# A change to a kernel

A Trainium2 kernel in raw Bass. Each change is traced through the code before it is run; then its result is given, and at the end why.

## The inputs

From the reference program:

~~~python
kernel_name = 'mk_hybrid_d1_jaxref_r8_850f54'
~~~

The reference program's inputs, by name, type and shape:

~~~text
L0_attn_a_x: float32 [2, 1024, 128]
L0_attn_a_norm_w: float32 [128]
L0_attn_a_in_w: float32 [512, 128]
L0_attn_a_in_b: float32 [512]
L0_attn_a_dwa_k: float32 [256, 1, 4]
L0_attn_a_dwa_b: float32 [256]
L0_attn_a_A: float32 [256, 16]
L0_attn_a_Bm: float32 [16, 256]
L0_attn_a_sym_k: float32 [256, 1, 9]
L0_attn_a_sym_b: float32 [256]
L0_attn_a_pw_w: float32 [256, 256]
L0_attn_a_pw_b: float32 [256]
L0_attn_a_ha_w: float32 [128, 256]
L0_attn_a_ha_b: float32 [128]
L0_attn_a_hb_w: float32 [128, 256]
L0_attn_a_hb_b: float32 [128]
L0_attn_a_fuse_w: float32 [256, 256]
L0_attn_a_fuse_b: float32 [256]
L0_attn_a_out_w: float32 [128, 256]
L0_attn_a_out_b: float32 [128]
L0_attn_b_qkv_w: float32 [384, 128]
L0_attn_b_qkv_b: float32 [384]
L0_attn_b_out_w: float32 [128, 128]
L0_attn_b_out_b: float32 [128]
L0_ffn_fast_b: float32 [16, 16]
L0_ffn_w_fc: float32 [512, 128]
L0_ffn_w_proj: float32 [128, 512]
L0_ffn_u: float32 [512, 16]
L0_ffn_v: float32 [16, 128]
L0_ffn_gate: float32 []
~~~

## The kernel

This version passes the check below. Parts that the changes do not touch are left out, as marked.

~~~python
import itertools
from contextlib import ExitStack
import concourse.bass as bass
from concourse import mybir
F32 = mybir.dt.float32
F32R = mybir.dt.float32r
ALU = mybir.AluOpType
ACT = mybir.ActivationFunctionType
AX = mybir.AxisListType
P = 128
B, L, D = 2, 1024, 128
NT = B * L // P
BT = L // P
CH = 512
NCH = B * L // CH
TC = CH // P
DI = 2 * D
KC = DI // P
DS = 16
DC = 4
KS = 9
PAD = 4
LP = L + 2 * PAD
HID = 512
KH = HID // P
RANK = 16
H, HD = 16, 8
QH = 4
GQ = H // QH
NQ = B * GQ
PARTS = 2
RJ = 2
HALF = 64
SHIFT_ROW = HALF - PARTS
NBUF = 3
NV = 2
VW = 32
VPAD = 16
VB = VPAD + VW
EPS_LN, EPS_RMS = 1e-5, 1e-6
SCALE = float(HD) ** -0.5
# ... lines 42 to 45 left out
O_BANK = 2
MBANKS = ((4, 5), (6, 7))
HT = QH * TC
# ... lines 49 to 73 left out
    return exps, turned_max, units, turned_o
E_EXP, E_TURN_MAX, M_UNIT, M_TURN_O = plan()
PROJECT_AT = (2, 3)
# ... lines 77 to 92 stand in the diff
    return EBANKS[slot % len(EBANKS)]
def m_banks(slot):
    return MBANKS[slot % 2]
def build(nc, ins, out):
# ... lines 97 to 99 left out
    with ctx:
        def sb(name, shape, dt=F32):
            return ctx.enter_context(nc.sbuf_tensor(name, shape, dt))
        def sem(name):
            return ctx.enter_context(nc.semaphore(name))
# ... lines 105 to 109 left out
        bm_n = sb("bm_n", [DS, DI])
        pw_n = sb("pw_n", [P, KC, DI])
        a_n = sb("a_n", [P, KC, DS])
        kdwa = sb("kdwa", [P, KC, DC])
        ksym = sb("ksym", [P, KC, KS])
# ... lines 115 to 118 left out
        u_n = sb("u_n", [P, KH, RANK])
        v_n = sb("v_n", [RANK, D])
        fb_n = sb("fb_n", [RANK, RANK])
        gate_n = sb("gate_n", [RANK, 1])
        vec_n = sb("vec_n", [NVEC, P])
# ... lines 124 to 126 left out
        ident = sb("ident", [P, P])
        vcol = sb("vcol", [P, NVEC])
        in_T = sb("in_T", [P, 4, D])
        hh_T = sb("hh_T", [P, 4, P])
        fu_T = sb("fu_T", [P, 2, DI])
        ob_T = sb("ob_T", [P, ROW_B + NVEC])
        vec_p = sb("vec_p", [NVEC, P])
        att_T = sb("att_T", [P, 4, P])
        u_T = sb("u_T", [RANK, HID])
        wp_T = sb("wp_T", [P, KH, D])
        fc_T = sb("fc_T", [P, HID])
# ... lines 138 to 144 stand in the diff
        v2 = sb("v2", [P, KC])
        v3 = sb("v3", [P, 1])
        w1 = sb("w1", [P, 1])
        cb = sb("cb", [P, KC])
        tern_fc = sb("tern_fc", [P, KH, D])
        tern_lo = sb("tern_lo", [P, HID])
        tern_pr = sb("tern_pr", [P, HID])
# ... lines 152 to 154 left out
        xr = sb("xr", [P, NT, D])
        h = sb("h", [P, NT, D])
        hT = sb("hT", [P, B * L])
        gate = sb("gate", [P, B, KC, L])
        val = sb("val", [P, B, KC, LP])
        acc = sb("acc", [P, B, KC, L])
        us = sb("us", [P, B, LP])
        st = sb("st", [P, 4, NT, 6])
        mv = sb("mv", [P, 4, NT, 2])
        small = sb("small", [P, 4, 8, NT])
        xr_c = sb("xr_c", [P, NT])
# ... lines 166 to 177 left out
        o_rc = sb("o_rc", [P, TC, QH, 2])
        attn = sb("attn", [P, NQ, HD, QH * BT])
        relu = gate_f[:, 0:NR * CH].rearrange("p (i c) -> p i c", i=NR)
# ... lines 181 to 188 stand in the diff
        ps = [ctx.enter_context(nc.psum_tensor(f"ps{i}", [P, 2 * CH], F32)) for i in range(4)]
        def bank(i):
# ... lines 191 to 198 stand in the diff
        s_w_in, s_w_taps, s_w_mix, s_vec = sem("s_w_in"), sem("s_w_taps"), sem("s_w_mix"), sem("s_vec")
        s_w_tern, s_w_ffn, s_w_att = sem("s_w_tern"), sem("s_w_ffn"), sem("s_w_att")
        ident_zero, ident_ready, pads_ready = sem("ident_zero"), sem("ident_ready"), sem("pads_ready")
# ... lines 202 to 215 stand in the diff
        qk_in = [sem(f"qk_in{r}") for r in range(NBUF)]
        shift_in, v4_ready = sem("shift_in"), sem("v4_ready")
        e_mm, e_read, pv_mm = sem("e_mm"), sem("e_read"), sem("pv_mm")
# ... lines 219 to 223 left out
        out_dst = out.rearrange("b (i p) d -> p (b i) d", p=P)
        vectors = [(at, v.rearrange("(m p) -> m p", p=P)) for at, v in (
# ... lines 226 to 240 stand in the diff
                sp.dma_start(dst, src).then_inc(s_w_taps, 16)
            sp.dma_start(wfc_n[:, :, :], wfc_d.rearrange("(m p) d -> p m d", p=P)).then_inc(s_w_tern, 16)
            sp.dma_start(wpr_n[:, :], wproj_d).then_inc(s_w_tern, 16)
            for dst, src in ((pw_n[:, :, :], pw_w.rearrange("(k p) c -> p k c", p=P)), (hb_n[:, :], hb_w),
                             (ha_n[:, :], ha_w), (fu_n[:, :, :], fuse_w.rearrange("(k p) c -> p k c", p=P)),
                             (ow_n[:, :], out_w), (bm_n[:, :], Bm_d)):
                sp.dma_start(dst, src).then_inc(s_w_mix, 16)
            sp.dma_start(u_n[:, :, :], u_d.rearrange("(m p) r -> p m r", p=P)).then_inc(s_w_ffn, 16)
# ... lines 249 to 261 stand in the diff
                    sp.wait_ge(wide_read, WIDE_QK + 2 * c + w + 1)
                    for i in range(PARTS):
                        sp.dma_start(scr[i, :, :, :].rearrange("x j t -> (x j) t"),
# ... lines 265 to 321 left out
        def _(pool):
# ... lines 323 to 326 left out
            for w in range(3):
                src = qkv_w.rearrange("(h w d) e -> w h d e", w=3, d=HD)[w]
# ... lines 329 to 331 left out
            pool.dma_start(ob_bc[:, :], out_b.rearrange("(a d) -> a d", a=1).broadcast_to([P, D])).then_inc(s_w_att, 16)
            src = qkv_b.rearrange("(a h w d) -> w a h d", a=1, w=3, d=HD)[2].broadcast_to([P, H, HD])
            pool.dma_start(bv_bc[:, :].rearrange("p (h d) -> p h d", d=HD), src).then_inc(s_w_att, 16)
# ... lines 335 to 344 stand in the diff
            for i in range(NT):
                pool.tensor_scalar(xr[:, i, :], x[:, i, :], xr_c[:, i:i + 1], small[:, 0, 6, i:i + 1],
                                   ALU.mult, ALU.add).then_inc(xr_step, 1)
            pool.wait_ge(s_w_att, 16 * 7)
# ... lines 349 to 360 stand in the diff
            pool.wait_ge(v4_zero, NV)
            for r in range(NBUF):
# ... lines 363 to 390 left out
                if n + 1 < NQ:
                    split_shift(2 * n + 2)
# ... lines 393 to 400 stand in the diff
                c = i % NCH
                act.wait_ge(turn_mm, i + 1)
                act.activation(hT[:, c * CH:(c + 1) * CH], bank(i % 2), ACT.Copy).then_inc(turned, 1)
            def ev(k, dst, src, func=ACT.Copy, **kw):
                act.wait_ge(setup_mm, k)
# ... lines 406 to 416 stand in the diff
                for at, (q, m) in enumerate(IN_ORDER):
                    i = WIDE_IN + b * len(IN_ORDER) + at
                    act.wait_ge(wide_mm, i + 1)
                    src, bias = bank(2 + i % 4), vcol[:, IN_B + m:IN_B + m + 1]
                    if m < KC:
                        act.activation(gate[:, b, m, q * CH:(q + 1) * CH], src, ACT.Sigmoid,
                                       bias=bias).then_inc(wide_read, 1)
# ... lines 424 to 454 stand in the diff
            for w in range(2):
                act.wait_ge(setup_mm, 6)
# ... lines 457 to 493 stand in the diff
            def first_parts(c):
                for w in range(2):
# ... lines 496 to 501 left out
            def rectify(c, wide0, sq0):
                for m in range(KH):
# ... lines 504 to 506 left out
                        act.wait_ge(sq_ready, sq0 + n - NR + 1)
                    act.activation(relu[:, n % NR, :], bank(2 + i % 4), ACT.Relu).then_inc(wide_read, 1)
# ... lines 509 to 516 stand in the diff
            rectify(1, WIDE_F1, 0)
            turn_copy(TURN_F1 + 3)
            stds(2, 0)
# ... lines 520 to 576 left out
        def _(dve):
            steps = [0]
            def settled(ins):
                steps[0] += 1
                ins.then_inc(dve_step, 1)
                dve.wait_ge(dve_step, steps[0])
# ... lines 583 to 597 left out
            def norm(f, c):
                lo, hi = TC * c, TC * (c + 1)
                dve.wait_ge(std_ready, VAR0[f] + c + 1)
                settled(dve.reciprocal(small[:, f, 2, lo:hi], small[:, f, 1, lo:hi]))
                settled(dve.scalar_tensor_tensor(out=small[:, f, 3, lo:hi], in0=mv[:, f, lo:hi, 0], scalar=-1.0,
                                                 in1=small[:, f, 2, lo:hi], op0=ALU.mult, op1=ALU.mult))
                for i in range(lo, hi):
                    ins = dve.tensor_scalar(h[:, i, :], x[:, i, :], small[:, f, 2, i:i + 1],
# ... lines 606 to 644 stand in the diff
                              apply_absolute_value=True).then_inc(dve_step, 1)
            steps[0] += 1
# ... lines 647 to 662 left out
            dve.wait_ge(dve_step, steps[0])
            dve.tensor_tensor(tern_fc[:, :, :].rearrange("p m d -> p (m d)"),
# ... lines 665 to 713 stand in the diff
                    dve.wait_ge(wide_read, i + 1)
                    if c >= 2 and m == 0:
# ... lines 716 to 721 left out
            def qkv_out(c):
# ... lines 723 to 730 left out
                dve.tensor_tensor(v_tok[:, tiles, :], bank(6 + TOK_V[c] % 2).rearrange("p (i d) -> p i d", d=D),
                                  bv_bc[:, :].unsqueeze(1).broadcast_to([P, TC, D]), ALU.add).then_inc(tok_read, 1)
# ... lines 733 to 747 stand in the diff
            for c in range(NCH):
                if c + 1 < NCH:
# ... lines 750 to 811 left out
                    squares(c + 1, WIDE_F2, TOK_F2)
                take_tokens(TOK_F2, c)
# ... lines 814 to 825 stand in the diff
                for t in range(TC):
                    mm = pe.transpose(bank(i % 2)[:, t * P:(t + 1) * P], src(t), ident[:, :])
                mm.then_inc(turn_mm, 1)
            def turn_h(f, i):
                c = i % NCH
                pe.wait_ge(xn_ready, f * NCH + c + 1)
                turn(i, lambda t: h[:, TC * c + t, :])
            def wide(i, pairs):
                if i >= 4:
                    pe.wait_ge(wide_read, i - 3)
                for k, (w, a) in enumerate(pairs):
                    mm = pe.matmul(bank(2 + i % 4), w, a, start=(k == 0), stop=(k == len(pairs) - 1))
                mm.then_inc(wide_mm, 1)
            def tokens(i, pairs):
                if i >= 2:
                    pe.wait_ge(tok_read, i - 1)
                for t in range(TC):
                    group = pairs(t)
                    for k, (a, w) in enumerate(group):
# ... lines 845 to 865 stand in the diff
                    turn_h(0, TURN_MIX + 2 * b + q)
                for at, (q, m) in enumerate(IN_ORDER):
# ... lines 868 to 876 stand in the diff
                    at = (2 * i + k) * P
                    mm = pe.transpose(bank(2)[:, at:at + P], src[:, k * P:(k + 1) * P], ident[:, :])
            mm.then_inc(setup_mm, 1)
            for a in range(2):
                for o in range(KC):
                    at = a * DI + o * P
                    mm = pe.transpose(bank(3)[:, at:at + P], fu_n[:, o, a * P:(a + 1) * P], ident[:, :])
            mm.then_inc(setup_mm, 1)
            for k in range(KC):
                pe.transpose(bank(4)[:, k * P:(k + 1) * P], ow_n[:, k * P:(k + 1) * P], ident[:, :])
                at = 2 * P + k * DS
                pe.transpose(bank(4)[:, at:at + DS], bm_n[:, k * P:(k + 1) * P], ident[0:DS, 0:DS])
            pe.wait_ge(vec_turned, 1)
            pe.transpose(bank(4)[:, ROW_B:ROW_B + NVEC], vec_p[:, :], ident[0:NVEC, 0:NVEC]).then_inc(setup_mm, 1)
            pe.wait_ge(s_w_att, 16 * 7)
# ... lines 892 to 968 stand in the diff
                    wide(wide0 + KH * c + m, [(fc_T[:, m * P:(m + 1) * P], hT[:, c * CH:(c + 1) * CH])])
            def proj(c, sq0, tok):
# ... lines 971 to 973 left out
            def qk(c):
                pe.wait_ge(turned, TURN_QKV + c + 1)
                for w in range(2):
# ... lines 977 to 983 stand in the diff
            turn_h(1, TURN_F1 + 3)
            fc(2, TURN_F1, WIDE_F1)
# ... lines 986 to 1128 left out
~~~

## The check

Each version is built for the chip and then run in the instruction-level simulator with its race detector on. The run must end, and the outputs must be finite and agree with the reference within bounds. A version can fail by a data race, a semaphore race, a deadlock, NaN or inf, wrong values, a read of memory that it has not written, or a refusal by the build. The simulator fills memory that was never written with NaN and refuses most reads of bytes that still belong to an earlier tile.

## Change 1, to the kernel above

~~~diff
--- before.py
+++ after.py
@@ -77,16 +77,20 @@
 SHIFT = 16 * PARTS * 2
 LOADS = 16 * 3 * PARTS * 2
 STORED = 16 * 2 * PARTS
-IN_B, SYM_B, DWA_B, PW_B, HA_B, HB_B, FU_B, NORM, BQ, BK = 0, 4, 6, 8, 10, 11, 12, 14, 15, 16
-NVEC = 17
+IN_B, SYM_B, DWA_B, PW_B, HA_B, HB_B, FU_B, NORM, BQ, BK, SYM_X = 0, 4, 6, 8, 10, 11, 12, 14, 15, 16, 17
+QD = P // 4
+NVEC = SYM_X + 4
 ROW_B = 2 * P + KC * DS
 TURN_MIX, TURN_F1, TURN_QKV, TURN_F2 = (NCH * i for i in range(4))
 TOK_MIX, TOK_F1, TOK_V, TOK_AO, TOK_F2 = [0, 1, 2, 3], [4, 5, 7, 9], [6, 8, 10, 11], [12, 13, 14, 15], [16, 17, 18, 19]
-VAR0 = (0, 1, 1 + NCH, 1 + 2 * NCH)
+VAR0 = (0, 2, 2 + NCH, 2 + 2 * NCH)
 WIDE_IN = 0
 IN_ORDER = [(0, 2), (0, 3), (1, 2), (1, 3), (0, 0), (0, 1), (1, 0), (1, 1)]
 WIDE_Y = WIDE_IN + 4 * NCH
 WIDE_F1 = WIDE_Y + KC * NCH
+WBX_READY, CB_READY, WP_READY = 16, 19, 21
+Y_BANKS = (2, 3, 4, 5, 6, 7, 0, 1)
+CONV_BANKS = (0, 1, 6, 7)
 WIDE_QK = WIDE_F1 + KH * NCH
 WIDE_F2 = WIDE_QK + 2 * NCH
 def e_bank(slot):
@@ -138,7 +142,9 @@
         z_s = sb("z_s", [RANK, HID])
         xy = sb("xy", [P, DI + DS])
         y1rep = sb("y1rep", [P, P])
-        wb_T = sb("wb_T", [P, KC, DI])
+        wb_T = sb("wb_T", [P, DI])
+        norm_col = sb("norm_col", [P, 1])
+        eye_q = sb("eye_q", [P, QD])
         g_T = sb("g_T", [P, DI])
         ua = sb("ua", [P, KC, P])
         v1 = sb("v1", [DS, 1])
@@ -181,8 +187,12 @@
         attn_f = attn[:, :, :, :].rearrange("p n d w -> p (n d w)")
         qk_s = [attn_f[:, 0:2 * PARTS * CH], gate_f[:, NR * CH:(NR + 2 * PARTS) * CH]]
         qk_s = [b.rearrange("p (w i c) -> p w i c", w=2, i=PARTS) for b in qk_s]
-        u_rows = h[:, :, :].rearrange("p i d -> p (i d)").rearrange("p (b l) -> p b l", b=B)
-        tap_bufs = [attn_f[:, i * CH:(i + 1) * CH] for i in range(4)]
+        wbx_T = attn_f[:, 0:4 * DI].rearrange("p (r o) -> p r o", r=4)
+        xy_x = attn_f[:, 4 * DI:4 * DI + 4 * P].rearrange("p (r c i) -> p r c i", r=4, c=NCH)
+        at = 4 * DI + 4 * P
+        diag = attn_f[:, at:at + KS * QD].rearrange("p (j i) -> p j i", j=KS)
+        u_q = us[:, :, :].rearrange("p b l -> p (b l)")[:, 0:CH]
+        mixed_q = [acc[:, r // 2, 1, r % 2 * CH:(r % 2 + 1) * CH] for r in range(4)]
         mx = sb("mx", [P, 2, HT])
         nm = sb("nm", [HT, P])
         nm_s = sb("nm_s", [HT, PARTS, P])
@@ -191,8 +201,6 @@
             return ps[i // 2][:, i % 2 * CH:(i % 2 + 1) * CH]
         def pair(i):
             return ps[i // 2][:, :]
-        def tap_buf(j):
-            return tap_bufs[(j - 1) % 4]
         q_scr = nc.dram_tensor("q_scr", [PARTS, B, 2, 2 * GQ * HD, RJ, CH], F32, kind="Internal").ap()
         k_scr = nc.dram_tensor("k_scr", [PARTS, B, 2 * GQ * HD, RJ, 2, CH], F32, kind="Internal").ap()
         s_x = [sem(f"s_x{c}") for c in range(NCH)]
@@ -202,14 +210,14 @@
         vec_turned, consts_ready, v4_zero, v4_ones = sem("vec_turned"), sem("consts_ready"), sem("v4_zero"), sem("v4_ones")
         dve_step, rc_ready, xr_step = sem("dve_step"), sem("rc_ready"), sem("xr_step")
         setup_mm, setup_ev, tern_ready, ua_ready = sem("setup_mm"), sem("setup_ev"), sem("tern_ready"), sem("ua_ready")
-        us_in = [sem(f"us_in{b}") for b in range(B)]
+        s_norm, diag_ready = sem("s_norm"), sem("diag_ready")
         var_ready, std_ready, xn_ready = sem("var_ready"), sem("std_ready"), sem("xn_ready")
         xr_coef, xr_ready = sem("xr_coef"), sem("xr_ready")
         turn_mm, turned = sem("turn_mm"), sem("turned")
         wide_mm, wide_read = sem("wide_mm"), sem("wide_read")
         tok_mm, tok_read = sem("tok_mm"), sem("tok_read")
         u_mm, u_read, conv_done, silu_done = sem("u_mm"), sem("u_read"), sem("conv_done"), sem("silu_done")
-        tap_ready, tap_added = sem("tap_ready"), sem("tap_added")
+        taps_mm, taps_silu = sem("taps_mm"), sem("taps_silu")
         sq_ready = sem("sq_ready")
         part0_ready = sem("part0_ready")
         scr_done = [sem(f"scr_done{i}") for i in range(2)]
@@ -226,15 +234,12 @@
             (IN_B, in_b), (SYM_B, sym_b), (DWA_B, dwa_b), (PW_B, pw_b), (HA_B, ha_b), (HB_B, hb_b), (FU_B, fuse_b),
             (NORM, norm_w))]
         q_k_biases = [(at, qkv_b.rearrange("(a h w d) -> w a h d", a=1, w=3, d=HD)[w]) for at, w in ((BQ, 0), (BK, 1))]
+        sym_x = sym_b.rearrange("(k r i) -> k r i", k=KC, r=4)[KC - 1].unsqueeze(1).broadcast_to([4, NCH, QD])
         block = ctx.enter_context(nc.Block())
         @block.sync
         def _(sp):
             for c in range(NCH):
                 sp.dma_start(x[:, TC * c:TC * c + TC, :], x_src[:, TC * c:TC * c + TC, :]).then_inc(s_x[c], 16)
-            for at, v in vectors[5:]:
-                sp.dma_start(vec_n[at:at + v.shape[0], :], v).then_inc(s_vec, 16)
-            for at, v in q_k_biases:
-                sp.dma_start(vec_n[at:at + 1, :].rearrange("a (h d) -> a h d", d=HD), v).then_inc(s_vec, 16)
             for dst, src in ((ksym[:, :, :], sym_k.rearrange("(k p) o t -> p k (o t)", p=P)),
                              (a_n[:, :, :], A_d.rearrange("(k p) s -> p k s", p=P)),
                              (kdwa[:, :, :], dwa_k.rearrange("(k p) o t -> p k (o t)", p=P))):
@@ -249,13 +254,6 @@
             sp.dma_start(v_n[:, :], v_d).then_inc(s_w_ffn, 16)
             sp.dma_start(fb_n[:, :], fb_d).then_inc(s_w_ffn, 16)
             sp.dma_start(gate_n[:, :], gate_d.broadcast_to([RANK, 1])).then_inc(s_w_ffn, 16)
-            sp.wait_ge(pads_ready, 5)
-            for b in range(B):
-                sp.wait_ge(u_read, 2 * (b + 1))
-                for t in range(DC):
-                    at = PAD + 1 - t
-                    sp.dma_start(us[32 * t:32 * t + 32, b, at:at + L],
-                                 u_rows[32 * t:32 * t + 32, b, :]).then_inc(us_in[b], 16)
             def store_parts(c):
                 b, half = divmod(c, 2)
                 for w, scr in ((0, q_scr[:, b, half, :, :, :]), (1, k_scr[:, b, :, :, half, :])):
@@ -335,10 +333,9 @@
             edges = val[:, :, :, :].rearrange("p b k l -> p (b k) l")
             pool.memset(edges[:, :, 0:PAD], 0.0).then_inc(pads_ready, 1)
             pool.memset(edges[:, :, PAD + L:LP], 0.0).then_inc(pads_ready, 1)
-            pool.memset(us[:, :, :], 0.0).then_inc(pads_ready, 1)
             pool.memset(ua[:, :, :], 0.0).then_inc(pads_ready, 1)
             pool.memset(y1rep[:, :], 0.0).then_inc(pads_ready, 1)
-            pool.wait_ge(s_vec, 16 * 10)
+            pool.wait_ge(s_vec, 16 * 11)
             pool.tensor_copy(vec_p[:, :].rearrange("n (a x j) -> n a j x", a=2, j=RJ),
                              vec_n[:, :].rearrange("n (a j x) -> n a j x", a=2, j=RJ)).then_inc(vec_turned, 1)
             pool.wait_ge(xr_coef, 2)
@@ -349,12 +346,6 @@
             for i in range(NT):
                 pool.wait_ge(xr_step, i + 1)
                 pool.tensor_tensor(xr[:, i, :], xr[:, i, :], ob_bc[:, :], ALU.add).then_inc(xr_ready, 1)
-            for j in range(1, KS):
-                pool.wait_ge(tap_ready, j + 1)
-                if j > 1:
-                    pool.wait_ge(tap_added, j - 1)
-                dst = acc[:, B - 1, KC - 1, CH:L]
-                pool.tensor_tensor(dst, dst, tap_buf(j), ALU.add).then_inc(tap_added, 1)
             pool.wait_ge(tok_read, TOK_MIX[-1] + 1)
             for r in range(NV):
                 pool.memset(v4[r][:, :, :, :], 0.0).then_inc(v4_zero, 1)
@@ -393,8 +384,12 @@
         @block.scalar
         def _(act):
             act.dma_start(in_n[:, :, :], in_w.rearrange("(m p) d -> p m d", p=P)).then_inc(s_w_in, 16)
-            for at, v in vectors[:5]:
+            act.dma_start(norm_col[:, :], norm_w.rearrange("(p a) -> p a", a=1)).then_inc(s_norm, 16)
+            for at, v in vectors:
                 act.dma_start(vec_n[at:at + v.shape[0], :], v).then_inc(s_vec, 16)
+            for at, v in q_k_biases:
+                act.dma_start(vec_n[at:at + 1, :].rearrange("a (h d) -> a h d", d=HD), v).then_inc(s_vec, 16)
+            act.dma_start(vec_n[SYM_X:SYM_X + 4, :].rearrange("r (c i) -> r c i", c=NCH), sym_x).then_inc(s_vec, 16)
             def root(f, lo, hi, k=0):
                 act.activation(small[:, f, k + 1, lo:hi], small[:, f, k, lo:hi], ACT.Sqrt).then_inc(std_ready, 1)
             def turn_copy(i):
@@ -406,11 +401,16 @@
                 act.activation(dst, src, func, **kw).then_inc(setup_ev, 1)
             def flat(w):
                 return w[:, :, :].rearrange("p m o -> p (m o)")
-            act.wait_ge(var_ready, 1)
-            act.activation(small[:, 0, 2:4, :], small[:, 0, 0:2, :], ACT.Sqrt).then_inc(std_ready, 1)
-            ev(1, vcol[:, :], bank(0)[:, 0:NVEC])
-            act.wait_ge(setup_ev, 1)
-            ev(2, flat(in_T), bank(1), ACT.Identity, scale=vcol[:, NORM:NORM + 1])
+            def first_std(b):
+                act.wait_ge(var_ready, b + 1)
+                tiles = slice(BT * b, BT * (b + 1))
+                act.activation(small[:, 0, 2:4, tiles], small[:, 0, 0:2, tiles], ACT.Sqrt).then_inc(std_ready, 1)
+            act.wait_ge(s_norm, 16)
+            ev(1, flat(in_T), bank(1), ACT.Identity, scale=norm_col[:, 0:1])
+            first_std(0)
+            ev(2, vcol[:, :], bank(0)[:, 0:NVEC])
+            first_std(1)
+            act.wait_ge(setup_ev, 2)
             for b in range(B):
                 for q in range(2):
                     turn_copy(TURN_MIX + 2 * b + q)
@@ -424,31 +424,9 @@
                     else:
                         act.activation(val[:, b, m - KC, PAD + q * CH:PAD + (q + 1) * CH], src, ACT.Identity,
                                        bias=bias).then_inc(wide_read, 1)
-            def causal_out(b):
-                for q in range(2):
-                    act.wait_ge(u_mm, 2 * b + q + 1)
-                    act.activation(u_rows[:, b, q * CH:(q + 1) * CH], bank(6 + q), ACT.Copy).then_inc(u_read, 1)
-            def tap(j):
-                k, src = KC - 1, val[:, B - 1, KC - 1, j + CH:j + L]
-                if j == 0:
-                    act.activation(acc[:, B - 1, k, CH:L], src, ACT.Identity, scale=ksym[:, k, 0:1],
-                                   bias=vcol[:, SYM_B + k:SYM_B + k + 1]).then_inc(tap_ready, 1)
-                else:
-                    if j > 4:
-                        act.wait_ge(tap_added, j - 4)
-                    act.activation(tap_buf(j), src, ACT.Identity, scale=ksym[:, k, j:j + 1]).then_inc(tap_ready, 1)
             def silu(b):
-                for k in range(KC):
-                    if (b, k) == (B - 1, KC - 1):
-                        act.wait_ge(tap_added, KS - 1)
-                        act.wait_ge(conv_done, 2 * KC * B - 1)
-                    else:
-                        act.wait_ge(conv_done, 2 * (KC * b + k + 1))
-                    act.activation(acc[:, b, k, :], acc[:, b, k, :], ACT.Silu).then_inc(silu_done, 1)
-            act.wait_ge(pads_ready, 5)
-            act.wait_ge(s_w_taps, 16 * 3)
-            act.wait_ge(wide_read, WIDE_IN + 8 * B)
-            causal_out(0)
+                act.wait_ge(conv_done, 2 * (b + 1))
+                act.activation(acc[:, b, 0, :], acc[:, b, 0, :], ACT.Silu).then_inc(silu_done, 1)
             ev(3, flat(hh_T), bank(2))
             ev(4, flat(fu_T), bank(3))
             ev(5, ob_T[:, :], bank(4)[:, 0:ROW_B + NVEC])
@@ -457,37 +435,40 @@
                 act.activation(att_T[:, w, :].rearrange("p (a x j) -> p a j x", a=2, j=RJ),
                                bank(5)[:, w * P:(w + 1) * P].rearrange("p (a j x) -> p a j x", a=2, j=RJ), ACT.Copy)
             ev(6, flat(att_T)[:, 2 * P:4 * P], bank(5)[:, 2 * P:4 * P])
-            tap(0)
-            tap(1)
-            causal_out(1)
-            tap(2)
-            ev(7, u_T[:, :], bank(6)[0:RANK, :])
-            ev(8, flat(wp_T), bank(7))
+            for r in range(4):
+                act.wait_ge(taps_mm, 1)
+                act.activation(mixed_q[r], bank(CONV_BANKS[r]), ACT.Silu,
+                               bias=vcol[:, SYM_X + r:SYM_X + r + 1]).then_inc(taps_silu, 1)
             silu(0)
-            tap(3)
-            ev(9, xy[:, :], bank(0)[:, 0:DI + DS])
-            ev(10, z_s[:, :], bank(1)[0:RANK, :], ACT.Identity, scale=gate_n[:, 0:1])
-            ev(11, v1[:, :], bank(4)[0:DS, 0:1])
-            act.wait_ge(setup_ev, 9)
+            ev(7, xy[:, :], bank(3)[:, 0:DI + DS])
+            act.wait_ge(setup_ev, 7)
+            act.activation(xy_x, xy[:, P:DI].rearrange("p (r i) -> p r i", r=4).unsqueeze(2).broadcast_to(
+                [P, 4, NCH, QD]), ACT.Copy)
             for t in range(DC):
                 ins = act.activation(y1rep[:, 32 * t:32 * t + DS], xy[:, DI:DI + DS], ACT.Copy)
             ins.then_inc(setup_ev, 1)
-            ev(12, flat(wb_T), bank(2))
-            ev(13, g_T[:, :], bank(3)[:, 0:DI])
-            tap(4)
-            tap(5)
-            tap(6)
-            ev(14, fc_T[:, :], bank(6))
-            ev(15, v2[:, :], bank(0)[:, 0:KC])
-            tap(7)
-            ev(16, w1[:, :], bank(1)[:, 0:1], ACT.Identity, bias=vcol[:, HB_B:HB_B + 1])
-            ev(17, v3[:, :], bank(7)[:, 0:1], ACT.Identity, bias=vcol[:, HA_B:HA_B + 1])
-            tap(8)
+            ev(8, v1[:, :], bank(4)[0:DS, 0:1])
+            ev(9, w1[:, :], bank(4)[:, 1:2], ACT.Identity, bias=vcol[:, HB_B:HB_B + 1])
+            ev(10, u_T[:, :], bank(5)[0:RANK, :])
+            act.wait_ge(u_mm, 1)
+            act.activation(u_q, bank(2), ACT.Copy).then_inc(u_read, 1)
+            ev(11, z_s[:, :], bank(4)[0:RANK, :], ACT.Identity, scale=gate_n[:, 0:1])
+            ev(12, v2[:, :], bank(5)[:, 0:KC])
+            act.wait_ge(setup_mm, 13)
+            act.activation(wb_T[:, :], bank(6)[:, 0:DI], ACT.Copy)
+            act.activation(g_T[:, :], bank(6)[:, DI:2 * DI], ACT.Copy).then_inc(setup_ev, 1)
+            for i in range(2):
+                act.wait_ge(setup_mm, 14)
+                act.activation(wbx_T[:, 2 * i:2 * i + 2, :].rearrange("p r o -> p (r o)"), bank(i),
+                               ACT.Copy).then_inc(setup_ev, 1)
+            silu(1)
+            ev(15, v3[:, :], bank(7)[:, 0:1], ACT.Identity, bias=vcol[:, HA_B:HA_B + 1])
             for o in range(KC):
-                act.wait_ge(setup_mm, 18)
-                act.activation(cb[:, o:o + 1], bank(0)[:, o:o + 1], ACT.Identity,
+                act.wait_ge(setup_mm, 16)
+                act.activation(cb[:, o:o + 1], bank(7)[:, 4 + o:5 + o], ACT.Identity,
                                bias=vcol[:, FU_B + o:FU_B + o + 1]).then_inc(setup_ev, 1)
-            silu(1)
+            ev(17, flat(wp_T), bank(2))
+            ev(18, fc_T[:, :], bank(3))
             def stds(f, c):
                 act.wait_ge(var_ready, VAR0[f] + c + 1)
                 root(f, TC * c, TC * (c + 1))
@@ -509,8 +490,8 @@
             stds(1, 0)
             stds(1, 1)
             turn_copy(TURN_F1)
+            stds(1, 2)
             turn_copy(TURN_F1 + 1)
-            stds(1, 2)
             rectify(0, WIDE_F1, 0)
             turn_copy(TURN_F1 + 2)
             stds(1, 3)
@@ -606,39 +587,97 @@
                                             small[:, f, 3, i:i + 1], ALU.mult, ALU.add)
                     if i == hi - 1:
                         ins.then_inc(xn_ready, 1)
-            for c in range(NCH):
+            def x_stats(c):
                 dve.wait_ge(s_x[c], 16)
                 for i in range(TC * c, TC * (c + 1)):
                     dve.bn_stats(st[:, 0, i, :], x[:, i, :]).then_inc(dve_step, 1)
-            steps[0] += NT
-            for i in range(NT):
-                dve.wait_ge(dve_step, steps[0] - NT + i + 1)
-                dve.bn_aggr(mv[:, 0, i, :], st[:, 0, i, :]).then_inc(dve_step, 1)
-            steps[0] += NT
-            dve.wait_ge(dve_step, steps[0])
-            settled(dve.tensor_scalar(small[:, 0, 0, :], mv[:, 0, :, 1], EPS_LN, None, ALU.add))
-            dve.scalar_tensor_tensor(out=small[:, 0, 1, :], in0=small[:, 0, 0, :], scalar=EPS_RMS,
-                                     in1=mv[:, 0, :, 1], op0=ALU.mult, op1=ALU.add).then_inc(var_ready, 1)
-            dve.wait_ge(std_ready, 1)
-            settled(dve.reciprocal(small[:, 0, 4:6, :], small[:, 0, 2:4, :]))
-            settled(dve.scalar_tensor_tensor(out=small[:, 0, 7, :], in0=mv[:, 0, :, 0], scalar=-1.0,
-                                             in1=small[:, 0, 5, :], op0=ALU.mult, op1=ALU.mult))
-            for c in range(NCH):
+                steps[0] += TC
+            def x_vars(b):
+                lo, hi = BT * b, BT * (b + 1)
+                dve.wait_ge(dve_step, steps[0])
+                for i in range(lo, hi):
+                    dve.bn_aggr(mv[:, 0, i, :], st[:, 0, i, :]).then_inc(dve_step, 1)
+                steps[0] += BT
+                dve.wait_ge(dve_step, steps[0])
+                settled(dve.tensor_scalar(small[:, 0, 0, lo:hi], mv[:, 0, lo:hi, 1], EPS_LN, None, ALU.add))
+                dve.scalar_tensor_tensor(out=small[:, 0, 1, lo:hi], in0=small[:, 0, 0, lo:hi], scalar=EPS_RMS,
+                                         in1=mv[:, 0, lo:hi, 1], op0=ALU.mult, op1=ALU.add).then_inc(var_ready, 1)
+            def x_coefs(b):
+                lo, hi = BT * b, BT * (b + 1)
+                dve.wait_ge(std_ready, b + 1)
+                settled(dve.reciprocal(small[:, 0, 4:6, lo:hi], small[:, 0, 2:4, lo:hi]))
+                settled(dve.scalar_tensor_tensor(out=small[:, 0, 7, lo:hi], in0=mv[:, 0, lo:hi, 0], scalar=-1.0,
+                                                 in1=small[:, 0, 5, lo:hi], op0=ALU.mult, op1=ALU.mult))
+            def x_norm(c):
                 for i in range(TC * c, TC * (c + 1)):
                     ins = dve.tensor_scalar(h[:, i, :], x[:, i, :], small[:, 0, 5, i:i + 1],
                                             small[:, 0, 7, i:i + 1], ALU.mult, ALU.add)
                 ins.then_inc(xn_ready, 1)
-                if c == 1:
-                    dve.tensor_scalar(xr_c[:, :], small[:, 0, 4, :], 1.0, None, ALU.add).then_inc(xr_coef, 1)
-                    dve.scalar_tensor_tensor(out=small[:, 0, 6, :], in0=mv[:, 0, :, 0], scalar=-1.0,
-                                             in1=small[:, 0, 4, :], op0=ALU.mult, op1=ALU.mult).then_inc(xr_coef, 1)
+            x_stats(0)
+            x_stats(1)
+            x_vars(0)
+            x_stats(2)
+            x_coefs(0)
+            x_norm(0)
+            x_norm(1)
+            x_stats(3)
+            x_vars(1)
+            dve.wait_ge(ident_ready, 1)
+            settled(dve.tensor_reduce(eye_q[:, :], ident[:, :].rearrange("p (r i) -> p i r", r=4), AX.X, ALU.add))
             dve.wait_ge(s_w_taps, 16 * 3)
-            dve.wait_ge(pads_ready, 5)
+            dve.tensor_tensor(diag, eye_q[:, :].unsqueeze(1).broadcast_to([P, KS, QD]),
+                              ksym[:, KC - 1, :].unsqueeze(2).broadcast_to([P, KS, QD]),
+                              ALU.mult).then_inc(diag_ready, 1)
+            x_coefs(1)
+            x_norm(2)
+            x_norm(3)
+            dve.tensor_scalar(xr_c[:, :], small[:, 0, 4, :], 1.0, None, ALU.add).then_inc(xr_coef, 1)
+            dve.scalar_tensor_tensor(out=small[:, 0, 6, :], in0=mv[:, 0, :, 0], scalar=-1.0,
+                                     in1=small[:, 0, 4, :], op0=ALU.mult, op1=ALU.mult).then_inc(xr_coef, 1)
+            dve.wait_ge(s_w_taps, 16 * 3)
+            dve.wait_ge(pads_ready, 4)
             for k in range(KC):
                 for t in range(DC):
                     ins = dve.tensor_scalar(ua[:, k, 32 * t:32 * t + DS], a_n[:, k, :], kdwa[:, k, t:t + 1], None,
                                             ALU.mult)
             ins.then_inc(ua_ready, 1)
+            def conv(b, streams):
+                tap = {}
+                for j in range(KS):
+                    for k, lo, w in streams:
+                        src, dst = val[:, b, k, j + lo:j + lo + w], acc[:, b, k, lo:lo + w]
+                        if j == 0:
+                            ins = dve.tensor_scalar(dst, src, ksym[:, k, 0:1], vcol[:, SYM_B + k:SYM_B + k + 1],
+                                                    ALU.mult, ALU.add)
+                        else:
+                            dve.wait_ge(dve_step, tap[k, lo])
+                            ins = dve.scalar_tensor_tensor(out=dst, in0=src, scalar=ksym[:, k, j:j + 1], in1=dst,
+                                                           op0=ALU.mult, op1=ALU.add)
+                        if j < KS - 1:
+                            steps[0] += 1
+                            tap[k, lo] = steps[0]
+                            ins.then_inc(dve_step, 1)
+                        else:
+                            ins.then_inc(conv_done, 1)
+            def gated(m):
+                for c in range(NCH):
+                    b, q = divmod(c, 2)
+                    dve.wait_ge(wide_mm, WIDE_Y + NCH * m + c + 1)
+                    dve.scalar_tensor_tensor(out=gate[:, b, m, q * CH:(q + 1) * CH], in0=bank(Y_BANKS[NCH * m + c]),
+                                             scalar=cb[:, m:m + 1], in1=gate[:, b, m, q * CH:(q + 1) * CH],
+                                             op0=ALU.add, op1=ALU.mult).then_inc(wide_read, 1)
+            def mixed(c):
+                dve.wait_ge(tok_mm, TOK_MIX[c] + 1)
+                dve.wait_ge(xr_ready, TC * (c + 1))
+                add_tokens(TOK_MIX, c, xr)
+            def add_tokens(tok, c, base):
+                tiles = slice(TC * c, TC * (c + 1))
+                dve.tensor_tensor(x[:, tiles, :].rearrange("p i d -> p (i d)"), bank(6 + tok[c] % 2),
+                                  base[:, tiles, :].rearrange("p i d -> p (i d)"), ALU.add).then_inc(tok_read, 1)
+            dve.wait_ge(setup_ev, 2)
+            for b in range(B):
+                dve.wait_ge(wide_read, WIDE_IN + 8 * b + 4)
+                conv(b, [(0, 0, CH), (0, CH, CH)])
             dve.wait_ge(s_w_tern, 16 * 2)
             wfc = wfc_n[:, :, :]
             dve.tensor_reduce(sc[:, 0, 0:KH], wfc, AX.X, ALU.add,
@@ -665,49 +704,9 @@
                               tern_fc[:, :, :].rearrange("p m d -> p (m d)"), tern_lo[:, :],
                               ALU.subtract).then_inc(tern_ready, 1)
             dve.tensor_tensor(tern_pr[:, :], tern_pr[:, :], tern_pl[:, :], ALU.subtract).then_inc(tern_ready, 1)
-            def conv(b, streams):
-                tap = {}
-                for j in range(KS):
-                    for k, lo, w in streams:
-                        src, dst = val[:, b, k, j + lo:j + lo + w], acc[:, b, k, lo:lo + w]
-                        if j == 0:
-                            ins = dve.tensor_scalar(dst, src, ksym[:, k, 0:1], vcol[:, SYM_B + k:SYM_B + k + 1],
-                                                    ALU.mult, ALU.add)
-                        else:
-                            dve.wait_ge(dve_step, tap[k, lo])
-                            ins = dve.scalar_tensor_tensor(out=dst, in0=src, scalar=ksym[:, k, j:j + 1], in1=dst,
-                                                           op0=ALU.mult, op1=ALU.add)
-                        if j < KS - 1:
-                            steps[0] += 1
-                            tap[k, lo] = steps[0]
-                            ins.then_inc(dve_step, 1)
-                        else:
-                            ins.then_inc(conv_done, 2 * w // L)
-            def gated(b):
-                for q in range(2):
-                    for m in range(KC):
-                        i = WIDE_Y + (2 * b + q) * KC + m
-                        dve.wait_ge(wide_mm, i + 1)
-                        dve.scalar_tensor_tensor(out=gate[:, b, m, q * CH:(q + 1) * CH], in0=bank(2 + i % 4),
-                                                 scalar=cb[:, m:m + 1], in1=gate[:, b, m, q * CH:(q + 1) * CH],
-                                                 op0=ALU.add, op1=ALU.mult).then_inc(wide_read, 1)
-            def mixed(c):
-                dve.wait_ge(tok_mm, TOK_MIX[c] + 1)
-                dve.wait_ge(xr_ready, TC * (c + 1))
-                add_tokens(TOK_MIX, c, xr)
-            def add_tokens(tok, c, base):
-                tiles = slice(TC * c, TC * (c + 1))
-                dve.tensor_tensor(x[:, tiles, :].rearrange("p i d -> p (i d)"), bank(6 + tok[c] % 2),
-                                  base[:, tiles, :].rearrange("p i d -> p (i d)"), ALU.add).then_inc(tok_read, 1)
-            dve.wait_ge(setup_ev, 1)
-            dve.wait_ge(wide_read, WIDE_IN + 4)
-            conv(0, [(k, 0, L) for k in range(KC)])
-            dve.wait_ge(wide_read, WIDE_IN + 8 + 4)
-            conv(1, [(0, 0, CH), (0, CH, CH), (1, 0, CH)])
-            dve.wait_ge(setup_ev, 20)
+            dve.wait_ge(setup_ev, CB_READY)
             gated(0)
-            mixed(0)
-            mixed(1)
+            gated(1)
             def squares(c, wide0, tok):
                 for m in range(KH):
                     i = wide0 + KH * c + m
@@ -733,15 +732,16 @@
             def mix_stats(c):
                 dve.wait_ge(tok_read, TOK_MIX[c] + 1)
                 chunk_stats(1, c)
+            mixed(0)
             mix_stats(0)
+            mixed(1)
+            norm(1, 0)
             mix_stats(1)
-            norm(1, 0)
+            mixed(2)
             norm(1, 1)
-            gated(1)
-            mixed(2)
             mix_stats(2)
+            mixed(3)
             norm(1, 2)
-            mixed(3)
             mix_stats(3)
             squares(0, WIDE_F1, TOK_F1)
             norm(1, 3)
@@ -814,12 +814,12 @@
         @block.tensor
         def _(pe):
             pe.wait_ge(ident_ready, 1)
-            pe.wait_ge(s_vec, 16 * 10)
-            pe.transpose(bank(0)[:, 0:NVEC], vec_n[:, :], ident[0:NVEC, 0:NVEC]).then_inc(setup_mm, 1)
             pe.wait_ge(s_w_in, 16)
             for m in range(4):
                 mm = pe.transpose(bank(1)[:, m * P:(m + 1) * P], in_n[:, m, :], ident[:, :])
             mm.then_inc(setup_mm, 1)
+            pe.wait_ge(s_vec, 16 * 11)
+            pe.transpose(bank(0)[:, 0:NVEC], vec_n[:, :], ident[0:NVEC, 0:NVEC]).then_inc(setup_mm, 1)
             def turn(i, src):
                 if i >= 2:
                     pe.wait_ge(turned, i - 1)
@@ -845,21 +845,46 @@
                         mm = pe.matmul(bank(6 + i % 2)[:, t * P:(t + 1) * P], a, w,
                                        start=(k == 0), stop=(k == len(group) - 1))
                 mm.then_inc(tok_mm, 1)
-            def causal(b):
-                for q in range(2):
-                    if b:
-                        pe.wait_ge(u_read, 2 * (b - 1) + q + 1)
-                    for k in range(KC):
-                        mm = pe.matmul(bank(6 + q), ua[:, k, :], val[:, b, k, PAD + q * CH:PAD + (q + 1) * CH],
-                                       start=(k == 0), stop=(k == KC - 1))
+            def sym_taps():
+                for j in range(KS):
+                    for r in range(4):
+                        rows = slice(QD * r, QD * (r + 1))
+                        for c in range(NCH):
+                            b, q = divmod(c, 2)
+                            mm = pe.matmul(bank(CONV_BANKS[r])[QD * c:QD * (c + 1), :], diag[rows, j, :],
+                                           val[rows, b, KC - 1, q * CH + j:q * CH + j + CH],
+                                           start=(j == 0), stop=(j == KS - 1), tile_position=(QD * r, QD * c))
+                mm.then_inc(taps_mm, 1)
+            def causal(k):
+                for t in range(DC):
+                    for c in range(NCH):
+                        b, q = divmod(c, 2)
+                        at = PAD - 1 + t + q * CH
+                        mm = pe.matmul(bank(2)[QD * c:QD * (c + 1), :], ua[:, k, QD * t:QD * (t + 1)],
+                                       val[:, b, k, at:at + CH], start=(k == 0 and t == 0),
+                                       stop=(k == KC - 1 and t == DC - 1), tile_position=(0, QD * c))
+                if k == KC - 1:
                     mm.then_inc(u_mm, 1)
-            def y_mm(b, q, blocks=range(KC)):
-                pe.wait_ge(us_in[b], 16 * DC)
-                for m in blocks:
-                    cols = slice(q * CH, (q + 1) * CH)
-                    wide(WIDE_Y + (2 * b + q) * KC + m,
-                         [(wb_T[:, k, m * P:(m + 1) * P], acc[:, b, k, cols]) for k in range(KC)]
-                         + [(g_T[:, m * P:(m + 1) * P], us[:, b, PAD + q * CH:PAD + (q + 1) * CH])])
+            def y_mm(m):
+                cols = slice(m * P, (m + 1) * P)
+                for c in range(NCH):
+                    b, q = divmod(c, 2)
+                    pe.wait_ge(silu_done, b + 1)
+                    pe.matmul(bank(Y_BANKS[NCH * m + c]), wb_T[:, cols], acc[:, b, 0, q * CH:(q + 1) * CH],
+                              start=True, stop=False)
+                pe.wait_ge(u_read, 1)
+                for c in range(NCH):
+                    rows = slice(QD * c, QD * (c + 1))
+                    pe.matmul(bank(Y_BANKS[NCH * m + c]), g_T[rows, cols], u_q[rows, :], start=False, stop=False,
+                              tile_position=(QD * c, 0))
+                pe.wait_ge(setup_ev, WBX_READY)
+                for r in range(4):
+                    for c in range(NCH):
+                        rows = slice(QD * c, QD * (c + 1))
+                        mm = pe.matmul(bank(Y_BANKS[NCH * m + c]), wbx_T[rows, r, cols], mixed_q[r][rows, :],
+                                       start=False, stop=(r == 3), tile_position=(QD * c, 0))
+                        if r == 3:
+                            mm.then_inc(wide_mm, 1)
             pe.wait_ge(setup_ev, 2)
             for b in range(B):
                 for q in range(2):
@@ -868,9 +893,11 @@
                     c = 2 * b + q
                     pe.wait_ge(turned, TURN_MIX + c + 1)
                     wide(WIDE_IN + b * len(IN_ORDER) + at, [(in_T[:, m, :], hT[:, c * CH:(c + 1) * CH])])
-            pe.wait_ge(ua_ready, 1)
+            pe.wait_ge(turned, TURN_MIX + NCH)
+            pe.wait_ge(wide_read, WIDE_IN + 8 + 4)
+            pe.wait_ge(diag_ready, 1)
+            sym_taps()
             pe.wait_ge(wide_read, WIDE_IN + 8 * B)
-            causal(0)
             pe.wait_ge(s_w_mix, 16 * 6)
             for i, src in enumerate((hb_n, ha_n)):
                 for k in range(KC):
@@ -892,77 +919,74 @@
             for w in range(3):
                 pe.transpose(bank(5)[:, w * P:(w + 1) * P], qkv_n[:, w, :], ident[:, :])
             pe.transpose(bank(5)[:, 3 * P:4 * P], ao_n[:, :], ident[:, :]).then_inc(setup_mm, 1)
-            causal(1)
-            pe.wait_ge(u_read, 2 * B)
-            pe.wait_ge(s_w_ffn, 16 * 4)
-            for m in range(KH):
-                mm = pe.transpose(bank(6)[0:RANK, m * P:(m + 1) * P], u_n[:, m, :], ident[:, :])
-            mm.then_inc(setup_mm, 1)
-            pe.wait_ge(tern_ready, 2)
-            for m in range(KH):
-                mm = pe.transpose(bank(7)[:, m * P:(m + 1) * P], tern_pr[:, m * P:(m + 1) * P], ident[:, :])
-            mm.then_inc(setup_mm, 1)
+            pe.wait_ge(ua_ready, 1)
+            pe.wait_ge(setup_ev, 3)
+            causal(0)
             pe.wait_ge(setup_ev, 5)
             for k in range(KC):
-                pe.matmul(bank(0)[:, 0:DI], hh_T[:, k, :], pw_n[:, k, :], start=(k == 0), stop=(k == KC - 1))
+                pe.matmul(bank(3)[:, 0:DI], hh_T[:, k, :], pw_n[:, k, :], start=(k == 0), stop=(k == KC - 1))
             for k in range(KC):
-                mm = pe.matmul(bank(0)[:, DI:DI + DS], hh_T[:, KC + k, :], ob_T[:, DI + k * DS:DI + (k + 1) * DS],
+                mm = pe.matmul(bank(3)[:, DI:DI + DS], hh_T[:, KC + k, :], ob_T[:, DI + k * DS:DI + (k + 1) * DS],
                                start=(k == 0), stop=(k == KC - 1))
             mm.then_inc(setup_mm, 1)
-            pe.wait_ge(setup_ev, 7)
-            pe.matmul(bank(1)[0:RANK, :], fb_n[:, :], u_T[:, :], start=True, stop=True).then_inc(setup_mm, 1)
             for k in range(KC):
                 mm = pe.matmul(bank(4)[0:DS, 0:1], a_n[:, k, :], vcol[:, DWA_B + k:DWA_B + k + 1],
                                start=(k == 0), stop=(k == KC - 1))
             mm.then_inc(setup_mm, 1)
-            pe.wait_ge(setup_ev, 9)
             for k in range(KC):
-                mm = pe.matmul(bank(2)[:, k * DI:(k + 1) * DI], xy[:, k * P:(k + 1) * P], fu_T[:, 1, :],
-                               start=True, stop=True)
-            mm.then_inc(setup_mm, 1)
-            pe.wait_ge(setup_ev, 12)
-            pe.matmul(bank(3)[:, 0:DI], y1rep[:, :], fu_T[:, 0, :], start=True, stop=True).then_inc(setup_mm, 1)
-            pe.wait_ge(setup_ev, 14)
-            pe.wait_ge(silu_done, KC)
-            y_mm(0, 0, [0])
-            pe.matmul(bank(6), v_n[:, :], z_s[:, :], start=True, stop=False)
+                mm = pe.matmul(bank(4)[:, 1:2], hh_T[:, k, :], vcol[:, PW_B + k:PW_B + k + 1],
+                               start=(k == 0), stop=(k == KC - 1))
+            mm.then_inc(setup_mm, 1)
+            pe.wait_ge(setup_ev, 6)
+            pe.wait_ge(s_w_ffn, 16 * 4)
             for m in range(KH):
-                mm = pe.matmul(bank(6)[:, m * P:(m + 1) * P], tern_fc[:, m, :], ident[:, :], start=False,
-                               stop=(m == KH - 1))
-            mm.then_inc(setup_mm, 1)
-            y_mm(0, 0, [1])
+                mm = pe.transpose(bank(5)[0:RANK, m * P:(m + 1) * P], u_n[:, m, :], ident[:, :])
+            mm.then_inc(setup_mm, 1)
+            causal(1)
+            pe.wait_ge(setup_ev, 11)
+            pe.matmul(bank(4)[0:RANK, :], fb_n[:, :], u_T[:, :], start=True, stop=True).then_inc(setup_mm, 1)
             for k in range(KC):
-                mm = pe.matmul(bank(0)[:, k:k + 1], bm_n[:, k * P:(k + 1) * P], v1[:, :], start=True, stop=True)
-            mm.then_inc(setup_mm, 1)
-            for k in range(KC):
-                mm = pe.matmul(bank(1)[:, 0:1], hh_T[:, k, :], vcol[:, PW_B + k:PW_B + k + 1],
-                               start=(k == 0), stop=(k == KC - 1))
-            mm.then_inc(setup_mm, 1)
-            y_mm(0, 1, [0])
-            pe.wait_ge(setup_ev, 16)
+                mm = pe.matmul(bank(5)[:, k:k + 1], bm_n[:, k * P:(k + 1) * P], v1[:, :], start=True, stop=True)
+            mm.then_inc(setup_mm, 1)
+            pe.wait_ge(taps_silu, 4)
+            pe.matmul(bank(6)[:, 0:DI], xy[:, 0:P], fu_T[:, 1, :], start=True, stop=True)
+            pe.matmul(bank(6)[:, DI:2 * DI], y1rep[:, :], fu_T[:, 0, :], start=True, stop=True).then_inc(setup_mm, 1)
+            for r in range(4):
+                mm = pe.matmul(bank(r // 2)[:, r % 2 * DI:(r % 2 + 1) * DI], xy_x[:, r, :, :].rearrange("p c i -> p (c i)"),
+                               fu_T[:, 1, :], start=True, stop=True)
+            mm.then_inc(setup_mm, 1)
+            pe.wait_ge(setup_ev, 13)
             for k in range(KC):
                 mm = pe.matmul(bank(7)[:, 0:1], hh_T[:, KC + k, :], v2[:, k:k + 1],
                                start=(k == 0), stop=(k == KC - 1))
             mm.then_inc(setup_mm, 1)
-            y_mm(0, 1, [1])
-            pe.wait_ge(setup_ev, 18)
+            pe.wait_ge(setup_ev, 14)
+            y_mm(0)
+            pe.wait_ge(setup_ev, 17)
             for o in range(KC):
-                pe.matmul(bank(0)[:, o:o + 1], fu_T[:, 0, o * P:(o + 1) * P], v3[:, :], start=True, stop=False)
-                mm = pe.matmul(bank(0)[:, o:o + 1], fu_T[:, 1, o * P:(o + 1) * P], w1[:, :], start=False, stop=True)
-            mm.then_inc(setup_mm, 1)
-            pe.wait_ge(setup_ev, 20)
-            for b in range(B):
-                if b:
-                    pe.wait_ge(silu_done, KC * (b + 1))
-                    for q in range(2):
-                        y_mm(b, q)
-                    turn_h(1, TURN_F1)
-                    turn_h(1, TURN_F1 + 1)
-                for q in range(2):
-                    pe.wait_ge(wide_read, WIDE_Y + (2 * b + q + 1) * KC)
-                    tokens(TOK_MIX[2 * b + q],
-                           lambda t: [(gate[:, b, k, q * CH + t * P:q * CH + (t + 1) * P], ob_T[:, k * P:(k + 1) * P])
-                                      for k in range(KC)])
+                pe.matmul(bank(7)[:, 4 + o:5 + o], fu_T[:, 0, o * P:(o + 1) * P], v3[:, :], start=True, stop=False)
+                mm = pe.matmul(bank(7)[:, 4 + o:5 + o], fu_T[:, 1, o * P:(o + 1) * P], w1[:, :], start=False, stop=True)
+            mm.then_inc(setup_mm, 1)
+            pe.wait_ge(setup_ev, CB_READY)
+            y_mm(1)
+            pe.wait_ge(tern_ready, 2)
+            pe.wait_ge(wide_read, WIDE_Y + 1)
+            for m in range(KH):
+                mm = pe.transpose(bank(2)[:, m * P:(m + 1) * P], tern_pr[:, m * P:(m + 1) * P], ident[:, :])
+            mm.then_inc(setup_mm, 1)
+            pe.wait_ge(wide_read, WIDE_Y + 2)
+            pe.matmul(bank(3), v_n[:, :], z_s[:, :], start=True, stop=False)
+            for m in range(KH):
+                mm = pe.matmul(bank(3)[:, m * P:(m + 1) * P], tern_fc[:, m, :], ident[:, :], start=False,
+                               stop=(m == KH - 1))
+            mm.then_inc(setup_mm, 1)
+            for c in range(NCH):
+                b, q = divmod(c, 2)
+                pe.wait_ge(wide_read, WIDE_Y + NCH + c + 1)
+                tokens(TOK_MIX[c],
+                       lambda t: [(gate[:, b, k, q * CH + t * P:q * CH + (t + 1) * P], ob_T[:, k * P:(k + 1) * P])
+                                  for k in range(KC)])
+            turn_h(1, TURN_F1)
             def fc(c, turn0, wide0):
                 pe.wait_ge(turned, turn0 + c + 1)
                 for m in range(KH):
@@ -977,7 +1001,9 @@
                     wide(WIDE_QK + 2 * c + w, [(att_T[:, w, :], hT[:, c * CH:(c + 1) * CH])])
             def v(c):
                 tokens(TOK_V[c], lambda t: [(hT[:, c * CH + t * P:c * CH + (t + 1) * P], att_T[:, 2, :])])
+            pe.wait_ge(setup_ev, WP_READY)
             fc(0, TURN_F1, WIDE_F1)
+            turn_h(1, TURN_F1 + 1)
             turn_h(1, TURN_F1 + 2)
             fc(1, TURN_F1, WIDE_F1)
             proj(0, 0, TOK_F1)
~~~

### Trace

1. Hunks in order.
 - Constants: `NVEC` 17→21, `VAR0` (0, 2, 6, 10), new `WBX_READY, CB_READY, WP_READY`, `Y_BANKS`, `CONV_BANKS`.
 - Buffers: `wb_T` shrinks; `norm_col`, `eye_q` are new; `wbx_T`, `xy_x`, `diag` are views of `attn_f`, `u_q` of `us`, `mixed_q` of `acc`.
 - Semaphores: `us_in`, `tap_ready`, `tap_added` go; `s_norm`, `diag_ready`, `taps_mm`, `taps_silu` come.
 - Sync: vector loads and the shifted `us` copies go.
 - Pool: the `us` memset and the tap adds go; `s_vec` threshold becomes 16*11.
 - Scalar: takes all vector loads; evacuations renumbered; `act.wait_ge(pads_ready, 5)` goes.
 - Vector: statistics per batch, `diag` built, conv on k=0 only, `gated(m)` by block.
 - Tensor: `sym_taps`, tiled `causal`, `y_mm(m)`, reordered setup products.

2. Are the vector counts right? `vectors` holds 8 loads, q/k biases 2, `sym_x` 1: 11 DMAs, 176 in all, equal to 16*11. Rows 17..20 are `SYM_X`; the load splits 128 columns into c=4, i=32. All rows of `vec_n` are filled before its transpose. The counts agree.

3. Does `setup_mm` match its readers? The tensor queue gives 1 `in_T`, 2 vectors, 3 `hh_T`, 4 `fu_T`, 5 bank 4, 6 bank 5, 7 `xy`, 8 `v1`, 9 `w1`, 10 `u_T`, 11 `z_s`, 12 `v2`, 13 bank 6, 14 banks 0/1, 15 `v3`, 16 `cb`, 17 `wp_T`, 18 `fc_T`. The scalar waits use the same numbers.

4. `setup_ev`: ev(1..7) give 1..7, `y1rep` 8, ev(8..12) give 9..13, `g_T` 14, the two `wbx_T` copies 15 and 16, `v3` 17, `cb` 18 and 19, then 20 and 21. This equals `WBX_READY`=16, `CB_READY`=19, `WP_READY`=21. The PE wait at 11 covers `u_T`, and that at 13 covers `v2`. The numbering holds.

5. Statistics by batch: `VAR0[0]`=0 with two `var_ready` increments, then feature 1 starts at 2. `first_std(0)` waits 1 and `first_std(1)` waits 2; `x_coefs(b)` waits `std_ready` b+1. `x_vars(0)` aggregates tiles 0..7 after `steps`=8; `x_vars(1)` sees all 16 stats plus intermediate settled steps. Every increment is matched.

6. Is the arithmetic of the tap product kept? `eye_q[p, i]` is the identity folded over four 32-column groups. `diag[rows, j, :]` is then a 32×32 diagonal of `ksym` for row group r. Trip j=0, r=0, c=0 reads `val[0:32, 0, 1, 0:512]`; j=4, r=1, c=1 reads partitions 32..63, columns 516..1027; j=8, r=3, c=3 reads partitions 96..127 of batch 1, columns 520..1031, ending at LP=1032. Output partitions are 32c, the bank is chosen by r. Distinct row tiles use distinct banks, which the Trainium skill's PSUM page requires for concurrent tiles; column tiles of one bank occupy separate quadrants. The values and banks fit.

7. Causal shift: the old read was u at l-1+t. The new start `PAD - 1 + t + q * CH` gives the same offset. For k=0,t=0 each quadrant starts; for k=1,t=3 it stops. Bank 2 was evacuated by ev(3), waited at 3. `u_q` rows 32c hold chunk c, and `g_T[rows]` is the same replicated block. This closes.

8. `y_mm` also matches. `wbx_T` row 32c+i for r comes from `xy[:, P+32r+i]`, while `mixed_q[r]` row 32c+i is that channel at chunk c. Banks 2..5 follow `u_read`, ev(11), ev(12); the latter are within `setup_ev` 14. For m=1 banks 6,7,0,1 are evacuated by 19. The `u_read` wait comes after the first block-0 matmuls, which include bank 2. Is bank 2 still being read then? The scalar queue completes `u_q` before ev(11), and the PE already waited for `setup_ev` 14, so the order exists.

9. Bank 4 at 8 and 9: after the `v1` product increments, PE goes straight to `bank(4)[:, 1:2]`, while ev(8) may read `bank(4)[0:DS, 0:1]` at `setup_mm` 8. Does a wait separate them? None does. Bytes differ, but bank and quadrant 0 are the same. The Trainium skill's PSUM page counts this as a collision if simultaneous. Scalar work ahead of ev(8) (`silu(0)`, ev(7), copies) makes real overlap unlikely; by ordering alone it is open.

10. Who orders the zero pads before `sym_taps`? The trip j=0, c=0 reads `val` columns 0..511, so columns 0..3, and j=8, c=1 reads up to 1031, so columns 1028..1031. Those bytes are written by Pool: `pool.memset(edges[:, :, 0:PAD], 0.0).then_inc(pads_ready, 1)` and the next memset.

11. PE waits before `sym_taps()`: `ident_ready`, `s_w_in`, `s_vec`, `setup_ev`, `xn_ready`, `turned`, `wide_read`, `diag_ready`. `pads_ready` is not among them, so the order must come indirectly.
 - `wide_read` and `turned` come from Scalar. Its old `act.wait_ge(pads_ready, 5)` is deleted, and its interior `val` writes never waited for the pads.
 - `diag_ready` comes from Vector, whose `dve.wait_ge(pads_ready, 4)` stands later, after `x_norm(3)` and the `xr_c` work.
 - `xn_ready` 4 also precedes that wait.

12. Could `ident_ready` carry it? Its Pool lines are left out. The printed stretch from the `edges` line to the `xr` work contains no ident write. An ident made ahead of the pads says nothing of them. The former PE path had `pe.wait_ge(ua_ready, 1)` ahead of any `val` read, and `ua_ready` follows the Vector pads wait. Now that wait stands after `sym_taps`, before `causal(0)`. Thus the pad memsets and the tap matmuls have no ordering path in the printed code.

13. Is there a cycle? PE waits `taps_silu` 4, which needs `taps_mm`; `silu(0)` needs `conv_done` 2, produced without `cb`; `gated` waits `CB_READY`, produced by Scalar before `y_mm(1)`. For `y_mm(1)` no gated result is needed. No cycle appears.

14. Weighing: numbering, algebra and bank reuse hold. The missing order between the Pool pad memsets and the `sym_taps` reads exists on every schedule, though the memsets probably finish early in time. The bank 4 overlap points to the same class. The forecast is a reported data race on the `val` edges.

Verdict before the run: it fails with a data race (chance of passing: 13 in 100).

### Result

The version failed with a data race.

~~~text
RaceCondition: Single-core race (core 0)
READ(val) without proper synchronization with prior op WRITE(val) which is Pool instruction #15, but this READ is only synchronized with Pool instructions through #7.
Prior Instruction I-310 :  PL Memset out=[dt.float32@val_set:[[4128, 128], [1032, 4], [1, 4]]] mode=Const constant=0  update:S[pads_ready]++1
Current Instruction I-3240 :  PE Matmult wait:S[diag_ready]>=1 out=[dt.float32@ps0_set:[[1024, 32], [1, 512]]] in=[dt.float32@val_set+1032:[[4128, 32], [1, 512]], dt.float32@attn_set+1536:[[2048, 32], [1, 32]]] start_tensor_calc=True stop_tensor_calc=False tile_size=(32, 32) tile_position=(0, 0) 
~~~

## Trying a fix

Steps 10 to 12 found it: Pool #15, I-310, is the left-edge `val` memset; PE I-3240 reads at +1032 (k=1, j=0), ordered only through Pool #7. `sym_taps` needs its own `pads_ready` wait. Step 9's unordered bank 4 pair needs both products before the increment.

~~~diff
--- before.py
+++ after.py
@@ -897,4 +897,5 @@
             pe.wait_ge(wide_read, WIDE_IN + 8 + 4)
             pe.wait_ge(diag_ready, 1)
+            pe.wait_ge(pads_ready, 4)
             sym_taps()
             pe.wait_ge(wide_read, WIDE_IN + 8 * B)
@@ -933,9 +934,8 @@
                 mm = pe.matmul(bank(4)[0:DS, 0:1], a_n[:, k, :], vcol[:, DWA_B + k:DWA_B + k + 1],
                                start=(k == 0), stop=(k == KC - 1))
-            mm.then_inc(setup_mm, 1)
             for k in range(KC):
                 mm = pe.matmul(bank(4)[:, 1:2], hh_T[:, k, :], vcol[:, PW_B + k:PW_B + k + 1],
                                start=(k == 0), stop=(k == KC - 1))
-            mm.then_inc(setup_mm, 1)
+            mm.then_inc(setup_mm, 2)
             pe.wait_ge(setup_ev, 6)
             pe.wait_ge(s_w_ffn, 16 * 4)
~~~

Four Pool increments exist, and the printed Pool code reaches them before its waits on later results, so the new wait ends and covers both edges. The bank 4 products now finish together; the increment of 2 keeps `setup_mm` at 9 and every later number. No cycle arises, since neither product needs `ev(8)`. The remaining risk is a second fault hidden by the first among the many reused banks and views. Chance of passing: 82 in 100.

The patched version passed the check.

The run confirms that `pe.wait_ge(pads_ready, 4)` cures the reported race; the patched version was not run on a chip. A count of 2 would cover both edges, so 4 also orders the taps after the `ua` and `y1rep` memsets. Some Pool lines ahead of the memsets are left out, so it is the run, and not the printed code alone, that shows that the wait ends. The bank 4 hunk, which no run tested alone, rules out the overlap of `ev(8)` with the `w1` product. "needs both products before the increment" is too strong: a PE wait for `setup_ev` 9 before the `w1` product would also serve.

## Why change 1 failed

In the passing kernel, the old `causal` read only the interior of `val`, from `PAD + q * CH`, so those PE reads did not depend on the pad memsets. The reads that reached the pads were those of Vector's `conv` and Scalar's `tap`, each behind its own wait for `pads_ready` 5. The change gives the k=1 taps to PE, and `sym_taps` reads the pads with no such wait ahead of it.

The deciding rule is in the message, and the Trainium skill's architecture page agrees: engines run independently, and unsynchronised access to shared memory is a real hazard. A chip could read stale pads; whether timing would expose it was not run.

The trace in hindsight. The forecast was right, and by the real cause. Steps 10 and 11 decided it.

Step 12 rested on left-out Pool lines for where `ident` is written. The message settles that doubt: the order it reports stops before the edge memset.

Step 9 named a second hazard, in bank 4, which neither run reported. In the patched version the `w1` product's last matmul raises `setup_mm` by 2, so the wait of `ev(8)` for 8 holds until both products are done. "Unlikely" in step 9 and "probably finish early" in step 14 are guesses about timing, not run.

To carry over. When a read is added, moved to another engine or placed ahead of waits that it relied on, list every writer of the bytes it reads, padding included, and trace an ordering path from each one to the new read.
